# A change to a kernel

A Trainium2 kernel in Tile for eight cores. Each change is traced through the code before it is run; then its result is given, and at the end why.

## The reference

~~~python
import numpy as np
import jax
import jax.numpy as jnp
def _softmax(x, axis=-1):
    return jax.nn.softmax(x, axis=axis)
def _gelu(x):
    return jax.nn.gelu(x, approximate=True)
def _silu(x):
    return jax.nn.silu(x)
def _sigmoid(x):
    return jax.nn.sigmoid(x)
def _layernorm(x, axis=-1, eps=1e-05):
    m = jnp.mean(x, axis=axis, keepdims=True)
    v = jnp.var(x, axis=axis, keepdims=True)
    return (x - m) / jnp.sqrt(v + eps)
def _scatter_add(tgt, idx, src, axis=0):
    return tgt.at[idx].add(src)
def _segment_sum(src, seg, n):
    return jax.ops.segment_sum(src, seg, n)
kernel_name = 'mk_conv_preact_d2_conv_nhwc384_r4_81de7d'
def setup_float32(seed: int=0):
    np.random.seed(seed)
    _w = jnp.asarray
    def _rec_inputs():
        import jax
        import jax.numpy as jnp
        _gk = jax.random.key(0)
        x = -0.0001476 + 0.9999 * jax.random.normal(jax.random.fold_in(_gk, 1), (32, 56, 56, 96), jnp.float32)
        return x
    x = _rec_inputs()
    def _L0_conv_setup():
        import jax, jax.numpy as jnp
        import numpy as np
        B, H, W, C = (32, 56, 56, 96)
        HEADS, K, PAD, STRIDE = (12, 3, 1, 2)
        KK = K * K
        key = jax.random.key(0)
        ks = jax.random.split(key, 5)
        x = jax.random.normal(ks[0], (B, H, W, C), jnp.float32)
        W_v = jax.random.normal(ks[1], (C, C), jnp.float32) / np.float32(np.sqrt(C))
        W_a = jax.random.normal(ks[2], (C, KK * KK * HEADS), jnp.float32) / np.float32(np.sqrt(C))
        b_a = jnp.zeros((KK * KK * HEADS,), jnp.float32)
        W_o = jax.random.normal(ks[3], (C, C), jnp.float32) / np.float32(np.sqrt(C))
        b_o = jnp.zeros((C,), jnp.float32)
        return {'x': x, 'W_v': W_v, 'W_a': W_a, 'b_a': b_a, 'W_o': W_o, 'b_o': b_o}
    _L0_conv_all = _L0_conv_setup()
    _L0_conv_in = {k: v for k, v in _L0_conv_all.items() if k in ('W_v', 'W_a', 'b_a', 'W_o', 'b_o')}
    del _L0_conv_all
    def _L1_conv_setup():
        import jax, jax.numpy as jnp
        import numpy as np
        from jax import lax
        key = jax.random.key(0)
        k1, k2 = jax.random.split(key)
        x = jax.random.normal(k1, (16, 28, 28, 96), dtype=jnp.float32)
        w = jax.random.normal(k2, (3, 3, 96, 1), dtype=jnp.float32)
        return {'x': x, 'w': w}
    _L1_conv_all = _L1_conv_setup()
    _L1_conv_in = {k: v for k, v in _L1_conv_all.items() if k in ('w',)}
    del _L1_conv_all
    return {'x': x, 'L0_conv_W_v': _L0_conv_in['W_v'], 'L0_conv_W_a': _L0_conv_in['W_a'], 'L0_conv_b_a': _L0_conv_in['b_a'], 'L0_conv_W_o': _L0_conv_in['W_o'], 'L0_conv_b_o': _L0_conv_in['b_o'], 'L1_conv_w': _L1_conv_in['w']}
def reference_float32(x, L0_conv_W_v, L0_conv_W_a, L0_conv_b_a, L0_conv_W_o, L0_conv_b_o, L1_conv_w):
    import jax
    import jax.numpy as jnp
    def _L0_conv_ref(x, W_v, W_a, b_a, W_o, b_o):
        import jax, jax.numpy as jnp
        import numpy as np
        B, H, W, C = (32, 56, 56, 96)
        HEADS, K, PAD, STRIDE = (12, 3, 1, 2)
        KK = K * K
        b, hh, ww, c = x.shape
        hd = c // HEADS
        h, w = (-(-hh // STRIDE), -(-ww // STRIDE))
        scale = hd ** (-0.5)
        ii = (jnp.arange(h) * STRIDE)[:, None] + jnp.arange(K)
        jj = (jnp.arange(w) * STRIDE)[:, None] + jnp.arange(K)
        v = x @ W_v
        v_pad = jnp.pad(v, ((0, 0), (PAD, PAD), (PAD, PAD), (0, 0)))
        v_patch = v_pad[:, ii[:, :, None, None], jj[None, None, :, :], :]
        v_un = v_patch.transpose(0, 1, 3, 2, 4, 5).reshape(b, h * w, KK, HEADS, hd).transpose(0, 3, 1, 2, 4)
        x_pool = x.reshape(b, h, STRIDE, w, STRIDE, c).mean(axis=(2, 4))
        a = x_pool @ W_a + b_a
        a = a.reshape(b, h * w, HEADS, KK, KK).transpose(0, 2, 1, 3, 4)
        a = jax.nn.softmax(a * scale, axis=-1)
        out = jnp.einsum('bnpqk,bnpkd->bnpqd', a, v_un)
        out = out.transpose(0, 2, 3, 1, 4).reshape(b, h, w, K, K, c).transpose(0, 1, 3, 2, 4, 5)
        folded = jnp.zeros((b, hh + 2 * PAD, ww + 2 * PAD, c), x.dtype)
        folded = folded.at[:, ii[:, :, None, None], jj[None, None, :, :], :].add(out)
        y = folded[:, PAD:PAD + hh, PAD:PAD + ww, :]
        return y @ W_o + b_o
    def _L1_conv_ref(x, w):
        import jax, jax.numpy as jnp
        import numpy as np
        from jax import lax
        kh, kw, C, mult = w.shape
        w_clip = jnp.clip(w, -1.0, 1.0)
        binary_kernel = w_clip + lax.stop_gradient(jnp.sign(w_clip) - w_clip)
        k = binary_kernel.reshape(kh, kw, 1, C * mult)
        out = lax.conv_general_dilated(x, k, window_strides=(1, 1), padding='SAME', rhs_dilation=(1, 1), dimension_numbers=('NHWC', 'HWIO', 'NHWC'), feature_group_count=C)
        return out
    def _gn(v, G=32, eps=1e-05):
        B_, H_, W_, C_ = v.shape
        g = v.reshape(B_, H_, W_, G, C_ // G)
        m = jnp.mean(g, axis=(1, 2, 4), keepdims=True)
        s = jnp.var(g, axis=(1, 2, 4), keepdims=True)
        return ((g - m) / jnp.sqrt(s + eps)).reshape(v.shape)
    def _ln_c(v, eps=1e-06):
        m = jnp.mean(v, axis=-1, keepdims=True)
        s = jnp.var(v, axis=-1, keepdims=True)
        return (v - m) / jnp.sqrt(s + eps)
    def _ln_t(v, eps=1e-05):
        m = jnp.mean(v, axis=-1, keepdims=True)
        s = jnp.var(v, axis=-1, keepdims=True)
        return (v - m) / jnp.sqrt(s + eps)
    def _to_tokens(v):
        B_, H_, W_, C_ = v.shape
        return v.reshape(B_, H_ * W_, C_)
    def _from_tokens(t, like):
        return t.reshape(like.shape)
    x = x + _L0_conv_ref(_gn(x), L0_conv_W_v, L0_conv_W_a, L0_conv_b_a, L0_conv_W_o, L0_conv_b_o)
    x = x + _L1_conv_ref(_gn(x), L1_conv_w)
    return x
_drawn_inputs = setup_float32
def setup_float32(seed=0):
    import zlib
    import numpy as np
    out = dict(_drawn_inputs(seed))
    spreads = {'L0_conv_b_a': (0.0, 0.58), 'L0_conv_b_o': (0.0, 0.1)}
    factors = {}
    for name, (base, spread) in spreads.items():
        noise = np.random.default_rng([zlib.crc32(name.encode()), seed]).standard_normal(out[name].shape)
        drawn = base * np.exp(spread * noise) if base else spread * noise
        out[name] = jnp.asarray(drawn.astype(out[name].dtype))
    for name, factor in factors.items():
        out[name] = (out[name] * factor).astype(out[name].dtype)
    return out
def setup_inputs():
    return {k: jnp.asarray(v).astype(jnp.bfloat16) for k, v in setup_float32(0).items()}
def reference(**inputs):
    out = reference_float32(**{k: v.astype(jnp.float32) for k, v in inputs.items()})
    return jax.tree.map(lambda v: v.astype(jnp.bfloat16), out)
~~~

## The kernel

This version passes the check below.

~~~python
import numpy as np
from concourse import bass, mybir
from concourse.libnrt import (
    PhysicalAddress,
    get_dma_mask_from_physical,
    logical_to_physical_core_id,
)
BF = mybir.dt.bfloat16
F32 = mybir.dt.float32
AF = mybir.ActivationFunctionType
ALU = mybir.AluOpType
NIMG = 4
TLW = 9 * 512 + 16
NE = 492
def input_shard_spec():
    return {"x": (("core_a", "core_b", "hbm"), None, None, None)}
def V(ap, off, dims, p0=None, p1=None):
    a = ap[:] if p0 is None else ap[p0:p1]
    return bass.AP(a.tensor, a.offset + off, [a.ap[0]] + [list(d) for d in dims])
def _bf(a):
    import ml_dtypes
    return np.asarray(a, dtype=ml_dtypes.bfloat16)
GUARD = True
def kernel(tc, ins, outs):
    nc = tc.nc
    x, out = ins["x"], outs[0]
    w_v, w_a, b_a = ins["L0_conv_W_v"], ins["L0_conv_W_a"], ins["L0_conv_b_a"]
    w_o, b_o, w_c = ins["L0_conv_W_o"], ins["L0_conv_b_o"], ins["L1_conv_w"]
    rbuf = [
        nc.dram_tensor(f"rbuf{n}", [7, 56, 56, 96], BF) for n in range(NIMG)
    ]
    with (
        tc.sbuf_pool(name="const", bufs=1) as cp,
        tc.sbuf_pool(name="work", bufs=1) as wp,
        tc.psum_pool(name="ps", bufs=1) as pp,
        tc.collective(
            replica_groups=[list(range(8))],
            shared_outs=[rb[:] for rb in rbuf],
            sems=NIMG,
        ) as tcc,
    ):
        X = []
        for n in range(NIMG):
            t = cp.tile([128, 14 * 192], BF, name=f"X{n}")
            nc.gpsimd.memset(t[:], 0.0)
            X.append(t)
        for n in range(NIMG):
            for ib in range(4):
                nc.sync.dma_start(
                    out=V(X[n], 0, [[192, 14], [1, 192]], 32 * ib, 32 * ib + 28),
                    in_=x[n, 14 * ib : 14 * ib + 14, :, :].rearrange(
                        "r (j two) c -> j r (two c)", two=2
                    ),
                )
        def const(name, arr, dt):
            d = nc.inline_tensor(arr, name=name + "_d")
            t = cp.tile(list(arr.shape), dt, name=name)
            nc.scalar.dma_start(out=t[:], in_=d[:, :])
            return t
        eye = np.eye(128, dtype=np.float32)
        ident = const("ident", _bf(eye), BF)
        nident = const("nident", _bf(-eye), BF)
        identf = const("identf", eye[:96, :96].copy(), F32)
        i2 = const("i2", _bf(np.concatenate([eye[:64, :64]] * 2, 0)), BF)
        grp = np.kron(np.eye(32), np.ones((3, 3))).astype(np.float32) / (56 * 56 * 3.0)
        grpm = const("grpm", grp, F32)
        mj = (np.arange(128) % 32 < 27).astype(np.float32)
        mi = (np.arange(128) < 96).astype(np.float32)
        def mask(T, last):
            m = np.ones((128, T, 9, 12), np.float32)
            m1 = np.ones((128, 4 * T * 12))
            m3 = np.ones((128, T, 2, 12))
            m2 = np.ones((128, T, 2, 12)) * mj[:, None, None, None]
            m0 = np.ones((128, T, 12)) * mj[:, None, None]
            if last:
                m3[:, T - 1] *= mi[:, None, None]
                m0[:, T - 1] *= mi[:, None]
            return np.concatenate(
                [m1, m3.reshape(128, -1), m2.reshape(128, -1), m0.reshape(128, -1)], 1
            ).astype(np.float32)
        maskt = [const("mask0", mask(4, False), F32), const("mask1", mask(3, True), F32)]
        ones = cp.tile([128, 8], BF, name="ones")
        nc.gpsimd.memset(ones[:], 1.0)
        mhalf = cp.tile([96, 1], F32, name="mhalf")
        nc.gpsimd.memset(mhalf[:], -0.5)
        wa_st = cp.tile([97, 972], BF, name="wa_st")
        nc.scalar.dma_start(out=wa_st[0:96, :], in_=w_a[:, :])
        nc.scalar.dma_start(out=wa_st[96:97, :], in_=b_a[:].unsqueeze(0))
        wa = cp.tile([97, 2 * NE], BF, name="wa")
        def wcp(dst, cnt, src):
            dims = [c for c in cnt]
            so, ss = src
            sz = 1
            ds = []
            for c in reversed(dims):
                ds.insert(0, [sz, c])
                sz *= c
            nc.vector.tensor_copy(
                out=V(wa, dst, ds), in_=V(wa_st, so, [[s, c] for s, c in zip(ss, dims)])
            )
        for qi, q in enumerate((4, 5, 7, 8)):
            wcp(qi * 108, (3, 3, 12), (q * 9, (1, 3, 81)))
        wcp(432, (2, 2, 12), (4, (1, 3, 81)))
        wcp(480, (12,), (8, (81,)))
        B0 = NE
        for qi, q in enumerate((3, 6)):
            wcp(B0 + qi * 72, (2, 3, 12), (q * 9 + 1, (1, 3, 81)))
        wcp(B0 + 144, (2, 3, 12), (27, (27, 3, 81)))
        wcp(B0 + 216, (2, 3, 12), (9, (9, 1, 81)))
        for qi, q in enumerate((1, 2)):
            wcp(B0 + 288 + qi * 72, (3, 2, 12), (q * 9 + 3, (1, 3, 81)))
        wcp(B0 + 432, (3, 12), (0, (1, 81)))
        wcp(B0 + 468, (2, 12), (3, (3, 81)))
        wv_st = cp.tile([96, 96], BF, name="wv_st")
        nc.scalar.dma_start(out=wv_st[:], in_=w_v[:, :])
        wv = cp.tile([96, 96], BF, name="wv")
        nc.vector.tensor_copy(
            out=V(wv, 0, [[12, 8], [1, 12]]), in_=V(wv_st, 0, [[1, 8], [8, 12]])
        )
        wo = cp.tile([96, 96], BF, name="wo")
        for d in range(8):
            nc.scalar.dma_start(
                out=wo[12 * d : 12 * d + 12, :],
                in_=w_o.rearrange("(h d) n -> d h n", d=8)[d],
            )
        bo_st = cp.tile([96, 1], BF, name="bo_st")
        nc.scalar.dma_start(out=bo_st[:], in_=b_o[:].unsqueeze(1))
        bo = cp.tile([96, 1], F32, name="bo")
        nc.vector.tensor_copy(out=bo[:], in_=bo_st[:])
        wc_st = cp.tile([96, 9], BF, name="wc_st")
        nc.scalar.dma_start(
            out=wc_st[:], in_=w_c.rearrange("kh kw c o -> c (kh kw o)")
        )
        wcs = cp.tile([96, 9], F32, name="wcs")
        wcn = cp.tile([96, 9], F32, name="wcn")
        nc.vector.tensor_scalar(wcs[:], wc_st[:], 0.0, None, op0=ALU.is_gt)
        nc.vector.tensor_scalar(wcn[:], wc_st[:], 0.0, None, op0=ALU.is_lt)
        nc.vector.tensor_tensor(wcs[:], wcs[:], wcn[:], op=ALU.subtract)
        diag = cp.tile([96, 10, 96], BF, name="diag")
        for t in range(9):
            nc.vector.tensor_scalar(
                diag[:, t, :], ident[0:96, 0:96], wcs[:, t : t + 1], None, op0=ALU.mult
            )
        nc.vector.tensor_copy(out=diag[:, 9, :], in_=ident[0:96, 0:96])
        def pair(name, shape, dt=BF, n=2, p=96):
            r = []
            for k in range(n):
                t = cp.tile([p] + shape, dt, name=f"{name}{k}")
                nc.gpsimd.memset(t[:], 0.0)
                r.append(t)
            return r
        xT = pair("xT", [TLW])
        xn = pair("xn", [TLW])
        x1 = pair("x1", [TLW])
        xn2 = pair("xn2", [TLW], n=1) * 2
        xp = pair("xp", [8 * 128 + 16], p=97)
        for t in xp:
            nc.gpsimd.memset(t[96:97, :], 4.0)
        VT = pair("VT", [5 * 17 * 96], p=128)
        NB = 9
        def groupstats(st, tag):
            ps = pp.tile([96, 2], F32, name="gs_ps", tag="misc", bufs=2)
            nc.tensor.matmul(ps[:], grpm[:], st[:], start=True, stop=True)
            m = wp.tile([96, 2], F32, name="gs_m", tag="gs_m", bufs=2)
            nc.vector.tensor_copy(out=m[:], in_=ps[:])
            v = wp.tile([96, 1], F32, name="gs_v", tag="gs_v", bufs=2)
            nc.vector.scalar_tensor_tensor(
                out=v[:], in0=m[:, 0:1], scalar=m[:, 0:1], in1=m[:, 1:2],
                op0=ALU.mult, op1=ALU.subtract,
            )
            nc.vector.tensor_scalar(v[:], v[:], -1.0, 1e-5, op0=ALU.mult, op1=ALU.add)
            s = wp.tile([96, 1], F32, name="gs_s", tag="gs_s", bufs=2)
            nc.gpsimd.tensor_tensor(s[:], v[:], mhalf[:], op=ALU.pow)
            t = wp.tile([96, 1], F32, name="gs_t", tag="gs_t", bufs=2)
            nc.vector.scalar_tensor_tensor(
                out=t[:], in0=m[:, 0:1], scalar=-1.0, in1=s[:],
                op0=ALU.mult, op1=ALU.mult,
            )
            return s, t
        def interior(t, i0=0, ni=7):
            return V(t, (i0 + 1) * 512 + 2, [[32, 16 * ni], [1, 28]])
        def halos(t):
            nc.vector.tensor_copy(
                out=V(t, 8 * 512, [[128, 4], [1, 96]]),
                in_=V(t, 512 + 32, [[128, 4], [1, 96]]),
            )
            nc.vector.tensor_copy(
                out=V(t, 256 + 32, [[128, 2], [1, 96]]),
                in_=V(t, 7 * 512 + 256, [[128, 2], [1, 96]]),
            )
        def stageA(n):
            b = n % 2
            Xn = X[n]
            gr = pp.tile([96, 98], F32, name="gram", tag="misc", bufs=2)
            for k in range(28):
                blk = Xn[:, k * 96 : k * 96 + 96]
                nc.tensor.matmul(gr[:, 0:96], blk, blk, start=(k == 0), stop=(k == 27))
            for k in range(28):
                blk = Xn[:, k * 96 : k * 96 + 96]
                nc.tensor.matmul(
                    gr[:, 96:98], blk, ones[:, 0:2], start=(k == 0), stop=(k == 27)
                )
            st = wp.tile([96, 2], F32, name="st", tag="st", bufs=2)
            junk = wp.tile([96, 96], F32, name="junk", tag="junkg", bufs=2)
            nc.vector.tensor_copy(out=st[:, 0:1], in_=gr[:, 96:97])
            nc.vector.scalar_tensor_tensor(
                out=junk[:], in0=gr[:, 0:96], scalar=1.0, in1=identf[:],
                op0=ALU.mult, op1=ALU.mult, accum_out=st[:, 1:2],
            )
            s, t = groupstats(st, "a")
            for h in range(4):
                ni = 2 if h < 3 else 1
                ps = pp.tile([96, 1024], BF, name="xT_ps", tag="misc", bufs=2)
                for u in range(4 * ni):
                    k = 8 * h + u
                    nc.tensor.transpose(
                        ps[:, u * 128 : u * 128 + 128],
                        Xn[:, k * 96 : k * 96 + 96],
                        ident[:],
                    )
                nc.scalar.activation(
                    interior(xT[b], 2 * h, ni),
                    V(ps, 0, [[32, 16 * ni], [1, 28]]),
                    AF.Identity,
                )
            nc.vector.tensor_scalar(
                interior(xn[b]), interior(xT[b]), s[:], t[:], op0=ALU.mult, op1=ALU.add
            )
            halos(xn[b])
            tmp = wp.tile([96, 8, 256], BF, name="ptmp", tag="ptmp", bufs=1)
            nc.vector.tensor_tensor(
                tmp[:],
                V(xn[b], 512, [[512, 8], [1, 256]]),
                V(xn[b], 512 + 256, [[512, 8], [1, 256]]),
                op=ALU.add,
            )
            nc.vector.tensor_tensor(
                V(xp[b], 0, [[128, 8], [1, 128]], 0, 96),
                tmp[:, :, 0:128],
                tmp[:, :, 128:256],
                op=ALU.add,
            )
            for R0 in range(0, 17, 5):
                nr = min(5, 17 - R0)
                ps = pp.tile([128, 2, 512], F32, name="v_ps", tag="w2", bufs=3)
                for co in range(2):
                    for r in range(nr):
                        rr = R0 + r - 1
                        ro, i2_ = rr % 2, rr // 2
                        off = (i2_ + 1) * 512 + (2 * ro + co) * 128 + 2
                        nc.tensor.matmul(
                            ps[:, co, r * 96 : r * 96 + 96],
                            xn[b][:, off : off + 128],
                            wv[:],
                            start=True, stop=True,
                        )
                nc.scalar.activation(
                    V(VT[b], 17 * 96 + R0 * 96, [[17 * 96, 2], [1, nr * 96]]),
                    ps[:, :, 0 : nr * 96],
                    AF.Identity,
                )
            S = 17 * 96
            nc.scalar.dma_start(
                out=V(VT[b], 3 * S, [[1, 2 * S]], 0, 127),
                in_=V(VT[b], S, [[1, 2 * S]], 1, 128),
            )
            nc.scalar.dma_start(
                out=V(VT[b], 0, [[1, S]], 1, 128),
                in_=V(VT[b], 2 * S, [[1, S]], 0, 127),
            )
            E = []
            for bt, (i0, T) in enumerate(((0, 4), (4, 3))):
                e = wp.tile([128, T, 2 * NE], BF, name=f"E{bt}", tag=f"E{bt}", bufs=2)
                for ti in range(T):
                    ii = i0 + ti
                    ps = pp.tile([128, 2, 512], F32, name="l_ps", tag="w2", bufs=3)
                    def S_(di, dj):
                        o = (ii + di) * 128 + 2 + dj
                        return xp[b][:, o : o + 128]
                    segs = (
                        (0, 0, 432, S_(0, 0), 0),
                        (0, 432, 60, S_(1, 1), 432),
                        (1, 0, 216, S_(0, 1), NE),
                        (1, 216, 216, S_(1, 0), NE + 216),
                        (1, 432, 60, S_(1, 1), NE + 432),
                    )
                    for k, (bk, o, w, lhs, wo_) in enumerate(segs):
                        nc.tensor.matmul(
                            ps[:, bk, o : o + w], lhs, wa[:, wo_ : wo_ + w],
                            start=(o == 0), stop=not GUARD, skip_group_check=True,
                        )
                    if GUARD:
                        M = wp.tile([128, 9 * 12], F32, name="M", tag="M", bufs=2)
                        M2 = wp.tile([128, 5 * 12], F32, name="M2", tag="M2", bufs=2)
                        Mb = wp.tile([128, 9 * 12], BF, name="Mb", tag="Mb", bufs=2)
                        def red(dst, bk, o, nq, nk):
                            nc.vector.tensor_reduce(
                                out=dst.rearrange("p (q h) -> p q h", h=12),
                                in_=V(ps, bk * 512 + o, [[nk * 12, nq], [1, 12], [12, nk]]),
                                axis=mybir.AxisListType.X,
                                op=ALU.max,
                            )
                        red(M[:, 0:48], 0, 0, 4, 9)
                        red(M[:, 48:72], 1, 0, 2, 6)
                        red(M2[:, 0:24], 1, 144, 2, 3)
                        red(M2[:, 24:48], 1, 216, 2, 3)
                        red(M[:, 72:96], 1, 288, 2, 6)
                        red(M[:, 96:108], 1, 432, 1, 5)
                        red(M2[:, 48:60], 0, 432, 1, 4)
                        nc.vector.tensor_copy(out=Mb[:, 0:48], in_=M[:, 0:48])
                        nc.vector.tensor_tensor(
                            Mb[:, 48:108], M[:, 48:108], M2[:], op=ALU.max
                        )
                        subs = (
                            (0, 0, 4, 9, 0), (0, 432, 1, 5, 96),
                            (1, 0, 2, 6, 48), (1, 144, 2, 3, 48),
                            (1, 216, 2, 3, 72), (1, 288, 2, 6, 72),
                            (1, 432, 1, 5, 96),
                        )
                        for bk, o, nq, nk, mo in subs:
                            nc.tensor.matmul(
                                V(ps, bk * 512 + o, [[nk * 12, nq], [12, nk], [1, 12]]),
                                nident[:],
                                V(Mb, mo, [[12, nq], [0, nk], [1, 12]]),
                                start=False, stop=True, skip_group_check=True,
                            )
                    nc.scalar.activation(
                        e[:, ti, :].rearrange("p (b f) -> p b f", b=2),
                        ps[:, :, 0:NE],
                        AF.Exp,
                        scale=float(0.25 * 8.0 ** -0.5),
                    )
                dn = pp.tile([128, 512], F32, name="den", tag="misc", bufs=2)
                TS = 2 * NE
                o1, o3, o2, o0 = 0, 48 * T, 72 * T, 96 * T
                regs = (
                    (o1, 4, 108, [(k * 12) for k in range(9)], None),
                    (o3, 2, 72, [NE + 288 + k * 12 for k in range(6)],
                     (36, [NE + 216 + k * 12 for k in range(3)])),
                    (o2, 2, 72, [NE + k * 12 for k in range(6)],
                     (36, [NE + 144 + k * 12 for k in range(3)])),
                    (o0, 1, 0, [432 + k * 12 for k in range(4)]
                     + [NE + 432 + k * 12 for k in range(5)], None),
                )
                for ro_, nq, qs, offs, extra in regs:
                    lst = [(o, qs) for o in offs]
                    if extra:
                        lst += [(o, extra[0]) for o in extra[1]]
                    for k, (o, q_) in enumerate(lst):
                        nc.tensor.matmul(
                            dn[:, ro_ : ro_ + T * nq * 12].rearrange(
                                "p (t q h) -> p t q h", t=T, q=nq
                            ),
                            ident[:],
                            V(e, o, [[TS, T], [q_, nq], [1, 12]]),
                            start=(k == 0), stop=(k == len(lst) - 1),
                            skip_group_check=True,
                        )
                rf = wp.tile([128, 432], F32, name="rf", tag="rf", bufs=1)
                r = wp.tile([128, 432], BF, name="r", tag="r", bufs=2)
                W = 108 * T
                nc.vector.reciprocal(out=rf[:, 0:W], in_=dn[:, 0:W])
                nc.vector.tensor_tensor(
                    r[:, 0:W], rf[:, 0:W], maskt[bt][:], op=ALU.mult
                )
                def norm(o, nq, nk, ro_):
                    if nq > 1:
                        for t_ in range(T):
                            ap = V(e, t_ * TS + o, [[nk * 12, nq], [12, nk], [1, 12]])
                            nc.vector.tensor_tensor(
                                ap, ap,
                                V(r, ro_ + t_ * nq * 12, [[12, nq], [0, nk], [1, 12]]),
                                op=ALU.mult,
                            )
                    else:
                        ap = V(e, o, [[TS, T], [12, nk], [1, 12]])
                        nc.vector.tensor_tensor(
                            ap, ap, V(r, ro_, [[12, T], [0, nk], [1, 12]]), op=ALU.mult
                        )
                norm(0, 4, 9, o1)
                norm(432, 1, 4, o0)
                norm(NE, 2, 6, o2)
                norm(NE + 144, 2, 3, o2)
                norm(NE + 216, 2, 3, o3)
                norm(NE + 288, 2, 6, o3)
                norm(NE + 432, 1, 5, o0)
                def addto(od, dd, os_, ds):
                    a = V(e, od, dd)
                    nc.vector.tensor_tensor(a, a, V(e, os_, ds), op=ALU.add)
                addto(108 + 72, [[TS, T], [216, 2], [1, 36]],
                      NE + 144, [[TS, T], [36, 2], [1, 36]])
                addto(216 + 24, [[TS, T], [36, 6], [1, 12]],
                      NE + 216, [[TS, T], [12, 6], [1, 12]])
                addto(324 + 96, [[TS, T], [1, 12]], NE + 432, [[TS, T], [1, 12]])
                addto(NE + 72 + 24, [[TS, T], [36, 2], [1, 12]],
                      NE + 444, [[TS, T], [12, 2], [1, 12]])
                addto(NE + 288 + 72 + 48, [[TS, T], [1, 24]],
                      NE + 468, [[TS, T], [1, 24]])
                E.append(e)
            return E
        def stageB(n, E):
            b = n % 2
            VTb = VT[b]
            S = 17 * 96
            sums = wp.tile([96, 7], F32, name="x1s", tag="x1s", bufs=2)
            for ii in range(7):
                e, ti = (E[0], ii) if ii < 4 else (E[1], ii - 4)
                eo = ti * 2 * NE
                PR = wp.tile([128, 64 * 96 + 32], BF, name="PR", tag="PR", bufs=2)
                nc.gpsimd.memset(PR[:, 64 * 96 :], 0.0)
                r0 = 2 * ii * 96
                def prod(po, nq, ncc, nr, cs0, rofs, eofs):
                    w = ncc * nr * 96
                    for q in range(nq):
                        nc.vector.tensor_tensor(
                            V(PR, po + q * w, [[nr * 96, ncc], [12, nr * 8], [1, 12]])
                            if False
                            else V(PR, po + q * w, [[96, ncc * nr], [12, 8], [1, 12]]),
                            V(VTb, cs0 * S + r0 + rofs * 96, [[S, ncc], [1, nr * 96]]),
                            V(e, eo + eofs + q * ncc * nr * 12,
                              [[12, ncc * nr], [0, 8], [1, 12]]),
                            op=ALU.mult,
                        )
                prod(0, 4, 3, 3, 0, 0, 0)
                prod(3456, 2, 2, 3, 3, 0, NE)
                prod(3456 + 1152, 2, 3, 2, 0, 3, NE + 288)
                prod(3456 + 2304, 1, 2, 2, 3, 3, 432)
                lists = (
                    [k for k in range(0, 9)],
                    [k for k in range(9, 18)] + [36 + k for k in range(6)],
                    [k for k in range(18, 27)] + [48 + k for k in range(6)],
                    [k for k in range(27, 36)] + [42 + k for k in range(6)]
                    + [54 + k for k in range(6)] + [60 + k for k in range(4)],
                )
                ps = pp.tile([128, 2, 512], F32, name="y_ps", tag="w2", bufs=3)
                for cls, lst in enumerate(lists):
                    for k, pk in enumerate(lst):
                        for r in range(2):
                            nc.tensor.matmul(
                                ps[:, r, cls * 64 : cls * 64 + 64],
                                PR[64 * r : 64 * r + 64, pk * 96 : pk * 96 + 128],
                                i2[64 * r : 64 * r + 64, :],
                                start=(k == 0), stop=(k == len(lst) - 1),
                                tile_position=(64 * r, 0),
                                skip_group_check=True,
                            )
                yT = wp.tile([96, 512], BF, name="yT", tag="yT", bufs=2)
                nc.scalar.activation(
                    V(yT, 0, [[64, 2], [128, 4], [1, 64]]),
                    V(ps, 0, [[512, 2], [64, 4], [1, 64]], 0, 96),
                    AF.Identity,
                )
                px = pp.tile([96, 512], F32, name="px", tag="misc", bufs=2)
                nc.tensor.matmul(px[:], wo[:], yT[:], start=True, stop=False)
                o = (ii + 1) * 512 + 2
                nc.tensor.matmul(
                    px[:], ident[0:96, 0:96], xT[b][:, o : o + 512],
                    start=False, stop=True,
                )
                nc.scalar.activation(
                    interior(x1[b], ii, 1),
                    V(px, 0, [[32, 16], [1, 28]]),
                    AF.Identity,
                    bias=bo[:],
                    accum_out=sums[:, ii : ii + 1],
                )
            return sums
        def stageC(n, sums):
            b = n % 2
            st = wp.tile([96, 2], F32, name="st2", tag="st", bufs=2)
            nc.vector.tensor_reduce(
                out=st[:, 0:1], in_=sums[:], axis=mybir.AxisListType.X, op=ALU.add
            )
            nc.scalar.activation(
                interior(xn2[b]), interior(x1[b]), AF.Square, accum_out=st[:, 1:2]
            )
            s, t = groupstats(st, "c")
            nc.vector.tensor_scalar(
                interior(xn2[b]), interior(x1[b]), s[:], t[:], op0=ALU.mult, op1=ALU.add
            )
            halos(xn2[b])
            ob = wp.tile([128, 7 * 384], BF, name="ob", tag="ob", bufs=2)
            for h in range(4):
                ni = 2 if h < 3 else 1
                ps = pp.tile([128, 2, 512], F32, name="c_ps", tag="w2", bufs=3)
                for u in range(ni):
                    ii = 2 * h + u
                    for ro in range(2):
                        for co in range(2):
                            dst = ps[:, u, (2 * ro + co) * 96 : (2 * ro + co) * 96 + 96]
                            for tap in range(10):
                                if tap < 9:
                                    dr, dc = tap // 3 - 1, tap % 3 - 1
                                    r_, c_ = ro + dr, co + dc
                                    o = (
                                        (ii + 1 + r_ // 2) * 512
                                        + (2 * (r_ % 2) + c_ % 2) * 128
                                        + 2 + c_ // 2
                                    )
                                    src = xn2[b]
                                else:
                                    o = (ii + 1) * 512 + (2 * ro + co) * 128 + 2
                                    src = x1[b]
                                nc.tensor.matmul(
                                    dst, src[:, o : o + 128], diag[:, tap, :],
                                    start=(tap == 0), stop=(tap == 9),
                                )
                nc.scalar.activation(
                    ob[:, 2 * h * 384 : (2 * h + ni) * 384].rearrange(
                        "p (u f) -> p u f", u=ni
                    ),
                    ps[:, 0:ni, 0:384],
                    AF.Identity,
                )
            return ob
        def obv(ob, ib):
            return V(ob, 0, [[192, 14], [1, 192]], 32 * ib, 32 * ib + 28)
        def send(n, ob):
            for ib in range(4):
                nc.sync.dma_start(
                    out=out[n, 14 * ib : 14 * ib + 14, :, :].rearrange(
                        "r (j two) c -> j r (two c)", two=2
                    ),
                    in_=obv(ob, ib),
                )
            for arm in tc.SwitchCoreId([mybir.EngineType.Pool], n=256):
                rank = arm.logical % 8
                dst = logical_to_physical_core_id(
                    arm.logical - rank, arm.node_id_4 & 1, trn_type="TRN2"
                )
                if rank == 0:
                    if n == 0:
                        tcc.wait_entry_barrier(synchronizes=[rbuf[0][:]])
                else:
                    pa = PhysicalAddress.from_phys(dst)
                    mask = get_dma_mask_from_physical(arm.pa.phys, dst)
                    for ib in range(4):
                        tcc.remote_dma(
                            rbuf[n][rank - 1, 14 * ib : 14 * ib + 14, :, :].rearrange(
                                "r (j two) c -> j r (two c)", two=2
                            ),
                            obv(ob, ib),
                            remote_sem=tcc.sems[n],
                            pid=pa.pnc,
                            routing_id=pa.rid,
                            dma_engine_mask=mask,
                        )
        def recv(n):
            for arm in tc.SwitchCoreId(
                [mybir.EngineType.Pool, mybir.EngineType.SP], n=256
            ):
                rank = arm.logical % 8
                me = arm.pa.phys
                if rank == 0:
                    total = 0
                    for r in range(1, 8):
                        src = logical_to_physical_core_id(
                            arm.logical + r, arm.node_id_4 & 1, trn_type="TRN2"
                        )
                        total += 4 * bin(get_dma_mask_from_physical(src, me)).count("1")
                    tcc.wait_inc(tcc.sems[n], total, acquire=[rbuf[n][:]])
                    for r in range(1, 8):
                        nc.sync.dma_start(
                            out=out[4 * r + n].rearrange("a b c -> a (b c)"),
                            in_=rbuf[n][r - 1].rearrange("a b c -> a (b c)"),
                        )
        Es, sm = {}, {}
        Es[0] = stageA(0)
        Es[1] = stageA(1)
        for n in range(NIMG):
            sm[n] = stageB(n, Es[n])
            ob = stageC(n, sm[n])
            send(n, ob)
            if n + 2 < NIMG:
                Es[n + 2] = stageA(n + 2)
            if n > 0:
                recv(n - 1)
        recv(NIMG - 1)
~~~

## The check

Each version is built for the chip and then run in the instruction-level simulator with its race detector on. The run must end, and the outputs must be finite and agree with the reference within bounds. A version can fail by a data race, a semaphore race, a deadlock, NaN or inf, wrong values, a read of memory that it has not written, or a refusal by the build. The simulator fills memory that was never written with NaN and refuses most reads of bytes that still belong to an earlier tile. Tile gives a tile its slot at its first write; tiles of one tag take their slots in the order in which the code first writes them, while other ready work may be reordered; a deadlock over slots is found when the kernel is built. The race detector takes semaphore waits and drains, with what follows from them, as order. Queue order serves between TensorE's matmuls and transposes, except in the row-tile case below; on another engine it does not order a compute instruction's write after an earlier compute instruction's read, whatever the distance. It also counts as data races, when nothing orders them, two engines on one PSUM bank and 32-partition quadrant, reads included; two matmuls from different row tiles of one tiling mode into one bank and quadrant; and two Pool instructions in which different Q7 cores both read or both write the same 16 partitions, the cores being counted from each operand's start partition. A wait on an engine's compute instruction covers its earlier compute instructions. Most reads of SBUF or PSUM bytes last written under another tensor's name are refused, padding included.

## Change 1, to the kernel above

~~~diff
--- before.py
+++ after.py
@@ -20,7 +20,7 @@
 def _bf(a):
     import ml_dtypes
     return np.asarray(a, dtype=ml_dtypes.bfloat16)
-GUARD = True
+GUARD = False
 def kernel(tc, ins, outs):
     nc = tc.nc
     x, out = ins["x"], outs[0]
@@ -42,11 +42,11 @@
         X = []
         for n in range(NIMG):
             t = cp.tile([128, 14 * 192], BF, name=f"X{n}")
-            nc.gpsimd.memset(t[:], 0.0)
+            nc.vector.memset(t[:], 0.0)
             X.append(t)
         for n in range(NIMG):
             for ib in range(4):
-                nc.sync.dma_start(
+                (nc.sync if n or ib % 2 else nc.scalar).dma_start(
                     out=V(X[n], 0, [[192, 14], [1, 192]], 32 * ib, 32 * ib + 28),
                     in_=x[n, 14 * ib : 14 * ib + 14, :, :].rearrange(
                         "r (j two) c -> j r (two c)", two=2
@@ -66,20 +66,10 @@
         grpm = const("grpm", grp, F32)
         mj = (np.arange(128) % 32 < 27).astype(np.float32)
         mi = (np.arange(128) < 96).astype(np.float32)
-        def mask(T, last):
-            m = np.ones((128, T, 9, 12), np.float32)
-            m1 = np.ones((128, 4 * T * 12))
-            m3 = np.ones((128, T, 2, 12))
-            m2 = np.ones((128, T, 2, 12)) * mj[:, None, None, None]
-            m0 = np.ones((128, T, 12)) * mj[:, None, None]
-            if last:
-                m3[:, T - 1] *= mi[:, None, None]
-                m0[:, T - 1] *= mi[:, None]
-            return np.concatenate(
-                [m1, m3.reshape(128, -1), m2.reshape(128, -1), m0.reshape(128, -1)], 1
-            ).astype(np.float32)
-        maskt = [const("mask0", mask(4, False), F32), const("mask1", mask(3, True), F32)]
-        ones = cp.tile([128, 8], BF, name="ones")
+        big = 1.0e18
+        bigj = const("bigj", _bf(np.diag(big * (1.0 - mj))), BF)
+        bigi = const("bigi", _bf(np.diag(big * (1.0 - mi))), BF)
+        ones = cp.tile([128, 192], BF, name="ones")
         nc.gpsimd.memset(ones[:], 1.0)
         mhalf = cp.tile([96, 1], F32, name="mhalf")
         nc.gpsimd.memset(mhalf[:], -0.5)
@@ -136,27 +126,38 @@
         nc.vector.tensor_scalar(wcs[:], wc_st[:], 0.0, None, op0=ALU.is_gt)
         nc.vector.tensor_scalar(wcn[:], wc_st[:], 0.0, None, op0=ALU.is_lt)
         nc.vector.tensor_tensor(wcs[:], wcs[:], wcn[:], op=ALU.subtract)
-        diag = cp.tile([96, 10, 96], BF, name="diag")
-        for t in range(9):
-            nc.vector.tensor_scalar(
-                diag[:, t, :], ident[0:96, 0:96], wcs[:, t : t + 1], None, op0=ALU.mult
-            )
-        nc.vector.tensor_copy(out=diag[:, 9, :], in_=ident[0:96, 0:96])
+        diag = cp.tile([128, 10, 64], BF, name="diag")
+        nc.gpsimd.memset(diag[96:128, :, :], 0.0)
+        for p0, p1 in ((0, 64), (64, 96)):
+            for t in range(9):
+                nc.vector.tensor_scalar(
+                    diag[p0:p1, t, :], i2[p0:p1, :], wcs[p0:p1, t : t + 1], None,
+                    op0=ALU.mult,
+                )
+            nc.vector.tensor_copy(out=diag[p0:p1, 9, :], in_=i2[p0:p1, :])
         def pair(name, shape, dt=BF, n=2, p=96):
             r = []
             for k in range(n):
                 t = cp.tile([p] + shape, dt, name=f"{name}{k}")
-                nc.gpsimd.memset(t[:], 0.0)
                 r.append(t)
             return r
-        xT = pair("xT", [TLW])
+        S = 17 * 96
         xn = pair("xn", [TLW])
-        x1 = pair("x1", [TLW])
-        xn2 = pair("xn2", [TLW], n=1) * 2
+        x1 = pair("x1", [TLW], p=128)
+        xn2 = pair("xn2", [TLW], p=128)
         xp = pair("xp", [8 * 128 + 16], p=97)
-        for t in xp:
-            nc.gpsimd.memset(t[96:97, :], 4.0)
-        VT = pair("VT", [5 * 17 * 96], p=128)
+        VT = pair("VT", [5 * S], p=128)
+        PRs = pair("PR", [64 * 96 + 32], p=128)
+        for k in range(2):
+            nc.vector.memset(xn[k][:], 0.0)
+            nc.gpsimd.memset(xp[k][96:97, :], 4.0)
+            nc.gpsimd.memset(xp[k][0:96, 1024:], 0.0)
+            nc.gpsimd.memset(V(VT[k], 0, [[1, S]], 0, 1), 0.0)
+            nc.gpsimd.memset(V(VT[k], 3 * S, [[1, 2 * S]], 96, 128), 0.0)
+            nc.gpsimd.memset(PRs[k][:, 64 * 96 :], 0.0)
+        for k in range(2):
+            nc.gpsimd.memset(x1[k][:], 0.0)
+            nc.gpsimd.memset(xn2[k][:], 0.0)
         NB = 9
         def groupstats(st, tag):
             ps = pp.tile([96, 2], F32, name="gs_ps", tag="misc", bufs=2)
@@ -178,15 +179,15 @@
             )
             return s, t
         def interior(t, i0=0, ni=7):
-            return V(t, (i0 + 1) * 512 + 2, [[32, 16 * ni], [1, 28]])
+            return V(t, (i0 + 1) * 512 + 2, [[32, 16 * ni], [1, 28]], 0, 96)
         def halos(t):
             nc.vector.tensor_copy(
-                out=V(t, 8 * 512, [[128, 4], [1, 96]]),
-                in_=V(t, 512 + 32, [[128, 4], [1, 96]]),
+                out=V(t, 8 * 512, [[128, 4], [1, 96]], 0, 96),
+                in_=V(t, 512 + 32, [[128, 4], [1, 96]], 0, 96),
             )
             nc.vector.tensor_copy(
-                out=V(t, 256 + 32, [[128, 2], [1, 96]]),
-                in_=V(t, 7 * 512 + 256, [[128, 2], [1, 96]]),
+                out=V(t, 256 + 32, [[128, 2], [1, 96]], 0, 96),
+                in_=V(t, 7 * 512 + 256, [[128, 2], [1, 96]], 0, 96),
             )
         def stageA(n):
             b = n % 2
@@ -219,13 +220,12 @@
                         ident[:],
                     )
                 nc.scalar.activation(
-                    interior(xT[b], 2 * h, ni),
+                    interior(xn[b], 2 * h, ni),
                     V(ps, 0, [[32, 16 * ni], [1, 28]]),
                     AF.Identity,
-                )
-            nc.vector.tensor_scalar(
-                interior(xn[b]), interior(xT[b]), s[:], t[:], op0=ALU.mult, op1=ALU.add
-            )
+                    bias=t[:],
+                    scale=s[:],
+                )
             halos(xn[b])
             tmp = wp.tile([96, 8, 256], BF, name="ptmp", tag="ptmp", bufs=1)
             nc.vector.tensor_tensor(
@@ -260,14 +260,15 @@
                     AF.Identity,
                 )
             S = 17 * 96
-            nc.scalar.dma_start(
-                out=V(VT[b], 3 * S, [[1, 2 * S]], 0, 127),
-                in_=V(VT[b], S, [[1, 2 * S]], 1, 128),
-            )
-            nc.scalar.dma_start(
-                out=V(VT[b], 0, [[1, S]], 1, 128),
-                in_=V(VT[b], 2 * S, [[1, S]], 0, 127),
-            )
+            for p0, p1 in ((0, 112), (112, 127)):
+                nc.sync.dma_start(
+                    out=V(VT[b], 3 * S, [[1, 2 * S]], p0, p1),
+                    in_=V(VT[b], S, [[1, 2 * S]], p0 + 1, p1 + 1),
+                )
+                nc.sync.dma_start(
+                    out=V(VT[b], 0, [[1, S]], p0 + 1, p1 + 1),
+                    in_=V(VT[b], 2 * S, [[1, S]], p0, p1),
+                )
             E = []
             for bt, (i0, T) in enumerate(((0, 4), (4, 3))):
                 e = wp.tile([128, T, 2 * NE], BF, name=f"E{bt}", tag=f"E{bt}", bufs=2)
@@ -356,27 +357,26 @@
                             start=(k == 0), stop=(k == len(lst) - 1),
                             skip_group_check=True,
                         )
-                rf = wp.tile([128, 432], F32, name="rf", tag="rf", bufs=1)
+                W = 108 * T
+                masks = [(o2, 36 * T, bigj)]
+                if bt == 1:
+                    masks += [(o3 + 24 * (T - 1), 24, bigi), (o0 + 12 * (T - 1), 12, bigi)]
+                for mo, mw, mt in masks:
+                    nc.tensor.matmul(
+                        dn[:, mo : mo + mw], mt[:], ones[:, 0:mw],
+                        start=False, stop=True, skip_group_check=True,
+                    )
+                lf = wp.tile([128, 432], F32, name="lf", tag="lf", bufs=2)
                 r = wp.tile([128, 432], BF, name="r", tag="r", bufs=2)
-                W = 108 * T
-                nc.vector.reciprocal(out=rf[:, 0:W], in_=dn[:, 0:W])
-                nc.vector.tensor_tensor(
-                    r[:, 0:W], rf[:, 0:W], maskt[bt][:], op=ALU.mult
-                )
+                nc.scalar.activation(lf[:, 0:W], dn[:, 0:W], AF.Ln)
+                nc.scalar.activation(r[:, 0:W], lf[:, 0:W], AF.Exp, scale=-1.0)
                 def norm(o, nq, nk, ro_):
-                    if nq > 1:
-                        for t_ in range(T):
-                            ap = V(e, t_ * TS + o, [[nk * 12, nq], [12, nk], [1, 12]])
-                            nc.vector.tensor_tensor(
-                                ap, ap,
-                                V(r, ro_ + t_ * nq * 12, [[12, nq], [0, nk], [1, 12]]),
-                                op=ALU.mult,
-                            )
-                    else:
-                        ap = V(e, o, [[TS, T], [12, nk], [1, 12]])
-                        nc.vector.tensor_tensor(
-                            ap, ap, V(r, ro_, [[12, T], [0, nk], [1, 12]]), op=ALU.mult
-                        )
+                    ap = V(e, o, [[TS, T], [1, nq * nk * 12]])
+                    nc.vector.tensor_tensor(
+                        ap, ap,
+                        V(r, ro_, [[12, T * nq], [0, nk], [1, 12]]),
+                        op=ALU.mult,
+                    )
                 norm(0, 4, 9, o1)
                 norm(432, 1, 4, o0)
                 norm(NE, 2, 6, o2)
@@ -406,21 +406,17 @@
             for ii in range(7):
                 e, ti = (E[0], ii) if ii < 4 else (E[1], ii - 4)
                 eo = ti * 2 * NE
-                PR = wp.tile([128, 64 * 96 + 32], BF, name="PR", tag="PR", bufs=2)
-                nc.gpsimd.memset(PR[:, 64 * 96 :], 0.0)
+                PR = PRs[ii % 2]
                 r0 = 2 * ii * 96
                 def prod(po, nq, ncc, nr, cs0, rofs, eofs):
-                    w = ncc * nr * 96
-                    for q in range(nq):
-                        nc.vector.tensor_tensor(
-                            V(PR, po + q * w, [[nr * 96, ncc], [12, nr * 8], [1, 12]])
-                            if False
-                            else V(PR, po + q * w, [[96, ncc * nr], [12, 8], [1, 12]]),
-                            V(VTb, cs0 * S + r0 + rofs * 96, [[S, ncc], [1, nr * 96]]),
-                            V(e, eo + eofs + q * ncc * nr * 12,
-                              [[12, ncc * nr], [0, 8], [1, 12]]),
-                            op=ALU.mult,
-                        )
+                    w = nq * ncc * nr
+                    nc.vector.tensor_tensor(
+                        V(PR, po, [[1, w * 96]]),
+                        V(VTb, cs0 * S + r0 + rofs * 96,
+                          ([[0, nq]] if nq > 1 else []) + [[S, ncc], [1, nr * 96]]),
+                        V(e, eo + eofs, [[12, w], [0, 8], [1, 12]]),
+                        op=ALU.mult,
+                    )
                 prod(0, 4, 3, 3, 0, 0, 0)
                 prod(3456, 2, 2, 3, 3, 0, NE)
                 prod(3456 + 1152, 2, 3, 2, 0, 3, NE + 288)
@@ -451,12 +447,17 @@
                     AF.Identity,
                 )
                 px = pp.tile([96, 512], F32, name="px", tag="misc", bufs=2)
-                nc.tensor.matmul(px[:], wo[:], yT[:], start=True, stop=False)
-                o = (ii + 1) * 512 + 2
                 nc.tensor.matmul(
-                    px[:], ident[0:96, 0:96], xT[b][:, o : o + 512],
-                    start=False, stop=True,
-                )
+                    px[:], wo[:], yT[:], start=True, stop=False, skip_group_check=True
+                )
+                for c in range(4):
+                    k = 4 * ii + c
+                    nc.tensor.matmul(
+                        px[:, c * 128 : c * 128 + 128],
+                        X[n][:, k * 96 : k * 96 + 96],
+                        ident[:],
+                        start=False, stop=True, skip_group_check=True,
+                    )
                 nc.scalar.activation(
                     interior(x1[b], ii, 1),
                     V(px, 0, [[32, 16], [1, 28]]),
@@ -485,33 +486,39 @@
                 ps = pp.tile([128, 2, 512], F32, name="c_ps", tag="w2", bufs=3)
                 for u in range(ni):
                     ii = 2 * h + u
-                    for ro in range(2):
-                        for co in range(2):
-                            dst = ps[:, u, (2 * ro + co) * 96 : (2 * ro + co) * 96 + 96]
-                            for tap in range(10):
-                                if tap < 9:
-                                    dr, dc = tap // 3 - 1, tap % 3 - 1
-                                    r_, c_ = ro + dr, co + dc
-                                    o = (
-                                        (ii + 1 + r_ // 2) * 512
-                                        + (2 * (r_ % 2) + c_ % 2) * 128
-                                        + 2 + c_ // 2
-                                    )
-                                    src = xn2[b]
-                                else:
-                                    o = (ii + 1) * 512 + (2 * ro + co) * 128 + 2
-                                    src = x1[b]
+                    for cls in range(4):
+                        ro, co = cls // 2, cls % 2
+                        for tap in range(10):
+                            if tap < 9:
+                                dr, dc = tap // 3 - 1, tap % 3 - 1
+                                r_, c_ = ro + dr, co + dc
+                                o = (
+                                    (ii + 1 + r_ // 2) * 512
+                                    + (2 * (r_ % 2) + c_ % 2) * 128
+                                    + 2 + c_ // 2
+                                )
+                                src = xn2[b]
+                            else:
+                                o = (ii + 1) * 512 + cls * 128 + 2
+                                src = x1[b]
+                            for g in range(2):
+                                w = 64 - 32 * g
+                                d0 = (u * 4 + cls) * w
                                 nc.tensor.matmul(
-                                    dst, src[:, o : o + 128], diag[:, tap, :],
+                                    ps[:, g, d0 : d0 + w],
+                                    src[64 * g : 64 * g + 64, o : o + 128],
+                                    diag[64 * g : 64 * g + 64, tap, 0:w],
                                     start=(tap == 0), stop=(tap == 9),
+                                    tile_position=(64 * g, 0),
+                                    skip_group_check=True,
                                 )
-                nc.scalar.activation(
-                    ob[:, 2 * h * 384 : (2 * h + ni) * 384].rearrange(
-                        "p (u f) -> p u f", u=ni
-                    ),
-                    ps[:, 0:ni, 0:384],
-                    AF.Identity,
-                )
+                for g in range(2):
+                    w = 64 - 32 * g
+                    nc.scalar.activation(
+                        V(ob, 2 * h * 384 + 64 * g, [[96, 4 * ni], [1, w]]),
+                        V(ps, g * 512, [[w, 4 * ni], [1, w]]),
+                        AF.Identity,
+                    )
             return ob
         def obv(ob, ib):
             return V(ob, 0, [[192, 14], [1, 192]], 32 * ib, 32 * ib + 28)
@@ -561,8 +568,12 @@
                     tcc.wait_inc(tcc.sems[n], total, acquire=[rbuf[n][:]])
                     for r in range(1, 8):
                         nc.sync.dma_start(
-                            out=out[4 * r + n].rearrange("a b c -> a (b c)"),
-                            in_=rbuf[n][r - 1].rearrange("a b c -> a (b c)"),
+                            out=out[4 * r + n].rearrange("a b c -> (a b c)").rearrange(
+                                "(z e) -> z e", z=16
+                            ),
+                            in_=rbuf[n][r - 1].rearrange("a b c -> (a b c)").rearrange(
+                                "(z e) -> z e", z=16
+                            ),
                         )
         Es, sm = {}, {}
         Es[0] = stageA(0)
~~~

### Trace

1. Hunks in order.
- `GUARD = False`: no max subtraction; matmuls into `l_ps` get `stop=True`.
- X memsets move to Vector; half of image 0's loads move to the scalar queue.
- `maskt` goes; `bigj`, `bigi` (bf16 diagonals, 1e18) come; `ones` grows to [128, 192].
- `diag` becomes [128, 10, 64], built from `i2`.
- `pair` stops clearing; x1, xn2 take 128 partitions; `PRs` become const tiles; explicit memsets follow.
- `interior` and `halos` take partitions 0..96.
- xT is removed; the activation normalises straight into xn.
- VT shift DMAs split in two and move to sync.
- The denominator: mask matmuls into `dn`, then Ln and Exp in place of reciprocal and mask.
- `norm` and `prod` become single instructions.
- px adds X through transposing matmuls.
- The convolution runs in two row tiles, g = 0, 1.
- The recv copies are viewed as 16 rows.

2. Does GUARD off overflow? Logits are 4·(a + b), with 4.0 in row 96 of `xp` and a sum of four pixels; `scale=float(0.25 * 8.0 ** -0.5)` is 0.088. With unit-size a and b of spread 0.58 the exponents are a few units. Exp stays finite and positive. In `l_ps`, bank 0 starts at o=0 and its o=432 segment has start=False; bank 1 likewise. That first start clears the written bits of the whole 2 KiB bank, so the later segments overwrite. Columns 0..492 are written in both banks, which is what `ps[:, :, 0:NE]` reads.

3. Are all bytes written without the blanket memsets? xn, x1 and xn2 are cleared whole. xp: rows 0..96 get columns 0..1024 from the add and 1024.. from the memset; row 96 is all 4.0. The last read is ii=6, di=1, dj=1: 899..1027, inside. VT: blocks 1 and 2 are written by the activation on 128 partitions, R0 = 0, 5, 10, 15. Blocks 3 and 4 get 0..112 and 112..127 by DMA, and partition 127 from the memset of 96..128. Block 0 gets 1..113 and 113..128 by DMA, partition 0 by memset. PR: 36+12+12+4 = 64 blocks are written and the tail is memset; pk=63 reads up to 6176 = 64·96+32. Nothing is left unwritten.

4. `diag`: rows 0..64 and 64..96 come from `i2` at matching partitions, 96..128 are zero. With g=1, `diag[64:128, tap, 0:32]` maps channel 64+i to column i. Source rows 96..128 of x1 and xn2 are zero. Sound.

5. The masks. `regs` runs in the order o1, o3, o2, o0, and each group opens with `start=(k == 0)` in the one bank of `dn`. Then
`nc.tensor.matmul(dn[:, mo : mo + mw], mt[:], ones[:, 0:mw], start=False, stop=True, ...)`
with masks first on (o2, 36·T). Is that region still marked written? Trip bt=0, T=4: o1 = 0..192, o3 = 192..288, o2 = 288..384, o0 = 384..432. Here 36·T is 144, while o2 and o0 together are 24·4 + 12·4 = 144, so the width covers o2 and o0, matching the old mask on m2 and m0.

Bits by hand: o1 starts, clears the bank, sets 0..192. o3 starts, clears the bank, sets 192..288. o2 starts, clears, sets 288..384, and its remaining matmuls accumulate. o0's k=0 matmul starts: the Trainium skill's PSUM page states that a first_mm matmul clears the bits, not the data, over the whole bank in the quadrants written. So the bits of 288..384 go clear. Only 384..432 is set, and o0 accumulates correctly over its nine matmuls.

Now the mask matmul covers 288..432 with start=False. On 384..432 it adds. On 288..384 the bits are clear, so it overwrites: the o2 sums are replaced by diag(big·(1−mj))·ones, which is 0 where p % 32 < 27 and 1e18 elsewhere.

6. Could another order save it? All are TensorE matmuls on one tile and bank, in program order, and TensorE matmuls complete in program order. If the mask were placed ahead of o0, o0's later start would not fit the o0 half of the same mask instruction, which depends on o0's columns. The passing code itself depends on bank-wide clearing: the o=432 segments of `l_ps` would otherwise add to leftovers from earlier tiles.

7. Consequence. `nc.scalar.activation(lf[:, 0:W], dn[:, 0:W], AF.Ln)` takes Ln(0) on 27 of each 32 partitions over 96 columns: −inf. Then `AF.Exp, scale=-1.0` turns that into Exp(+inf) = +inf in `r`. `norm(NE, 2, 6, o2)` multiplies e by inf: positive times inf is inf. `addto` carries it on, and `prod` multiplies it by VT values of both signs and by zeros (block 0 at partition 0, pad rows), giving ±inf and NaN, which the y_ps matmuls then spread. This is image 0, bt=0, on every core.

For bt=1, T=3: o3 mask at 144+48 = 192..216, where bits are also clear since o2's start; the o3 sums of the last row pair are overwritten with 0 too. The o0 part, at 288+24, adds correctly.

8. Remaining places. `norm` on T rows: r at ro_ is laid out (t q h), so [12, T·nq], [0, nk], [1, 12] matches e's order. `prod`'s in0 has three free dims, as in1 already had; q repeats by step 0; the order agrees. px: one start over all 512 columns, then four adds of X transposed; bits are set, so they accumulate. Convolution: g picks bank g, so the two row tiles never share a bank; d0 reaches at most 7·64+64 = 512; each cls group ends before the next start in its bank. ob: widths 64 and 32 fill each 96. The recv view: 301056/16 = 18816, whole.

9. Space: xT (two tiles of 9248 bytes) and the masks leave; one more xn2 (9248) and a second `lf` (1728) come, while PR only moves pools. Growth is not a concern. The Pool memsets starting at partition 96 touch bytes that no other Pool memset of the same tile touches.

10. Weighing. One certain fault was found: the mask matmul overwrites the o2 denominators with zeros because o0's start cleared their bits, on every schedule and from the first image. The likely sight is inf out of Ln and Exp, then NaN downstream; finite wrong values would need Ln(0) to be finite in the simulator. No race or refusal was found ahead of it. The forecast is inf or NaN.

Verdict before the run: it produces NaN or inf (chance of passing: 4 in 100).

### Result

The version produced NaN or inf.

~~~text
concourse.bass_interp.WorkerFailure: Worker process crashed during simulation: 1 (exit code 1), 2 (exit code 1), 3 (exit code 1), 4 (exit code 1), 5 (exit code 1), 6 (exit code 1), 7 (exit code 1), 8 (exit code 1)
Worker 1 raised bass_rust.NonfiniteError: dt.float32@den_428_set:[[512, 128], [1, 432]]_acted has 10368 nonfinite elements, 18.75%
(The other workers' errors are in this exception's `raised`, and on stderr.)
~~~

## Trying a fix

Step 5 found it: the start of o0 clears the written bits of o2, so the masks overwrite. The 10368 nonfinite elements in `den` are 27 · 4 = 108 partitions times 96 columns, 18.75% of 128 · 432, as in step 7. The bank needs a single start.

~~~diff
--- before.py
+++ after.py
@@ -355,5 +355,5 @@
                             ident[:],
                             V(e, o, [[TS, T], [q_, nq], [1, 12]]),
-                            start=(k == 0), stop=(k == len(lst) - 1),
+                            start=(ro_ == 0 and k == 0), stop=(k == len(lst) - 1),
                             skip_group_check=True,
                         )
~~~

Only o1 starts, once per `dn` tile. The first matmuls of o3, o2 and o0 find clear bits and overwrite, as the later segments of `l_ps` do; the rest and all masks add. Columns 0..W stay set. Masked entries reach at most about 2e18, whose Ln is near 42, so both activations stay finite. No space or instruction is added. The risk left is a second fault in `norm`, `prod`, px or the row-tiled convolution, hidden so far; the recount finds none. Chance of passing: 87 in 100.

The patched version passed the check.

The run confirms that a single start per `dn` tile lets the mask matmuls add, and that `norm`, `prod`, px and the row-tiled convolution hid no second fault from the simulator. The patched version was not run on a chip. The patch cures the fault: it alters only a start flag, adds no order, and gives up neither overlap nor any part of the change. No other printed place needs mending.

## Why change 1 failed

The Trainium skill's PSUM page gives the deciding rule: a `first_mm` matmul clears the written bits, not the data, of the whole 2 KiB bank in the quadrants it writes, and a matmul without it overwrites where the bit is clear. The kernel before the change had the same starts, but nothing came back to a region after a later start; it masked on Vector.

On a chip the harm is real: the page measured this clearing on trn2, so the o2 denominators are lost whatever Ln returns for zero (not run).

The trace in hindsight. Step 5 decided it, walking the bits through o1, o3, o2 and o0 to the mask matmul. Two details in step 7 are false. The first, "the o3 sums of the last row pair are overwritten with 0 too", holds for partitions 0..95 only, since `bigi` puts 1e18 on 96..127. The second is "block 0 at partition 0" among the zeros that meet inf: the o2 weights meet VT blocks 3 and 4 through `prod(3456, 2, 2, 3, 3, 0, NE)` and, through the first `addto`, block 2, never block 0; the pad rows do give zeros. The spread to ±inf and NaN through `norm` and `prod` was not seen, because the simulator stopped at the Ln. The loss of the o3 sums at bt=1 was not seen either; the patched version removes that too. The other doubts of steps 2, 3, 4, 8 and 9 are closed for the simulator by the patched version, which keeps those lines.

To carry over. When a `start=False` matmul is appended after several groups in one PSUM bank, check whether a later group's start cleared the bits of the columns it should add to; on trn2 it then overwrites them.
